# A change to a kernel

A Trainium2 kernel in raw Bass. Each change is traced through the code before it is run; then its result is given, and at the end why.

## The inputs

The reference program's inputs, by name, type and shape:

~~~text
L0_attn_x: float32 [8, 256, 128]
L0_attn_Wq: float32 [1024, 128]
L0_attn_Wk: float32 [1024, 128]
L0_attn_Wv: float32 [2048, 128]
L0_attn_Wb: float32 [16, 128]
L0_attn_Wa: float32 [16, 128]
L0_attn_A_log: float32 [16]
L0_attn_dt_bias: float32 [16]
L0_attn_Wo: float32 [128, 2048]
L0_attn_conv_q: float32 [1024, 4]
L0_attn_conv_k: float32 [1024, 4]
L0_attn_conv_v: float32 [2048, 4]
L0_ffn_weight: float32 [128, 128]
L1_attn_wq: float32 [128, 128]
L1_attn_wk: float32 [32, 128]
L1_attn_wv: float32 [32, 128]
L1_attn_wo: float32 [128, 128]
L1_ffn_Wr: float32 [8, 128]
L1_ffn_Wg: float32 [8, 512, 128]
L1_ffn_Wu: float32 [8, 512, 128]
L1_ffn_Wd: float32 [8, 128, 512]
~~~

## The kernel

This version passes the check below. Parts that the changes do not touch are left out, as marked.

~~~python
import concourse.bass as bass
from concourse import mybir
from contextlib import ExitStack
F32 = mybir.dt.float32
BF16 = mybir.dt.bfloat16
ALU = mybir.AluOpType
ACT = mybir.ActivationFunctionType
AX = mybir.AxisListType
NB, T, D = 8, 256, 128
H, DK, DV = 16, 64, 128
NE, DFF = 8, 512
NP = NB // 2
# ... lines 13 to 16 left out
NN = NP * NG
RK = 10
LAG = 9
NTL = (4 * 128 * 2 + 127 * NE) // 128
NWT = 4
# ... lines 22 to 24 left out
def program(nc, x_d, wqkv_d, conv_d, wab_d, gate_d, wo_d, sgn_d, awq_d, awk_d, awv_d, awo_d,
            wr_d, wall_d, acst_d, ident_d, bmask_d, emask_d, lmask_d, sel_d, reset_d, tri_d, amask_d, disp_d, out_d):
    with ExitStack() as ctx:
# ... lines 28 to 51 left out
        CS = SM[:, 5632:5888].rearrange("p (q k h) -> p q k h", q=NP, k=4)
        gate = SM[0:80, 6400:6405]
        EX = SM[:, 0:3072].rearrange("p (i t) -> p i t", i=6)
        ahead = nc.dram_tensor("ahead", (NP, H, 2, 2, 256), F32, kind="Internal").ap()
# ... lines 56 to 84 left out
        WT = [KQf[:, 1536 * i:1536 * i + 1536] for i in range(NWT)]
# ... lines 86 to 96 left out
        XS = WQ[:, 0:128 * NTL].rearrange("p (k d) -> p k d", d=128)
        XE = WQ[:, 2048:2048 + 128 * NTL]
# ... lines 99 to 105 left out
        EK = WQ[:, 5344:5344 + NTL]
        T84 = WQ[:, 5360:5392].rearrange("p (e k) -> p e k", e=8)
        T88 = WQ[:, 5392:5456].rearrange("p (a b) -> p a b", a=8)
        TK8 = WQ[:, 5456:5456 + 8 * NTL].rearrange("p (k e) -> p k e", e=8)
# ... lines 110 to 112 left out
        xs = nc.dram_tensor("xs", (128 * NTL, 128), F32, kind="Internal").ap()
        ys = nc.dram_tensor("ys", (128 * NTL, 128), F32, kind="Internal").ap()
        AMf = flat(AMt[:, :, :, :, :])
        HB = [AMf[:, 4096 + i * 512:4608 + i * 512] for i in range(4)]
        YS = AMf[:, 6144:6144 + 128 * NTL].rearrange("p (k d) -> p k d", d=128)
# ... lines 118 to 136 left out
        CB = sb("CB", [128, 4, 8])
# ... lines 138 to 163 left out
        s_rp, s_rd, s_re, s_ps = (sem(f"s_{n}") for n in ("rp", "rd", "re", "ps"))
        s_z, s_sc, s_xl, s_xp, s_xc, s_yc, s_yd, s_yg = (sem(f"s_{n}") for n in ("z", "sc", "xl", "xp", "xc", "yc", "yd", "yg"))
        s_wt = [sem(f"s_wt{i}") for i in range(NWT)]
        s_g, s_u, s_rg, s_h, s_dn, s_xe = (sem(f"s_{n}") for n in ("g", "u", "rg", "h", "dn", "xe"))
        def ct_of(t):
            return (1 - t % 2) * 8 + (t // 2) % 8
        def squares_of(t):
            return (et, vc)[t // 2 % 2][:, t % 2, :] if t < NK0 else kc[:, t % 2, :]
        def ky_of(t):
            return (ky, vy)[t // 2 % 2 if t < NK0 else 0][:, t % 2]
        def kc_of(t):
            return (kc, qb)[t // 2 % 2 if t < NK0 else 0][:, t % 2, :]
        def kbank(t):
            return bank[t % 2 if t < NK0 else 3 - t % 2]
        def vbank(v):
            return bank[2 * (v % 2)]
        def obank(n, hh):
            return bank[1 if hh and n < NN - 3 else 6]
        def wbank(n, hh):
            return bank[1 if hh and n < NN - 3 else 4]
        def gbank(q):
            return bank[(3, 2, 1)[q % 3]]
        def wide(b):
            return b[:, :].rearrange("p (j n) -> p j n", j=NJ)
        def mask(lv, q):
            return lmask[q, lv:lv + 1, :].to_broadcast([q.stop - q.start, NJ, 64])
        def N4(n):
            return AMt[:, n % 3].rearrange("p h b (c n) -> p (h b) c n", c=3)
        def OT(n):
            return Vt[:, n % 4].rearrange("p h t n -> p h (t n)")
        ALL = slice(0, 128)
        NORMS = [(a, p, 4 * p, 4, xT[:, p % 3, :]) for a, p in
                 (("l0", 0), ("l0", 1), ("l0", 2), ("sg", 0), ("l0", 3), ("sg", 1), ("sg", 2))]
        NORMS += [("at", 0, 0, 4, xT[:, 2, :]), ("sg", 3, 12, 4, xT[:, 0, :]), ("at", 1, 4, 4, xT[:, 2, :])]
        for p in range(NP):
            NORMS.append(("ex", p, 4 * p, 4, xT[:, (p + 1) % 2, :]))
            if p + 2 < NP:
                NORMS.append(("at", p + 2, 4 * p + 8, 4, xT[:, 2, :]))
        NI = {(a, i): k for k, (a, i, _, _, _) in enumerate(NORMS)}
        GAP = {}
        for p in range(NP):
            if p:
                GAP[NG * p + 2] = ("gates", p)
            if 1 <= p < NP - 1:
                GAP[NG * p + 7] = ("norm", ("l0", p + 1))
            if p < NP - 1:
                GAP[NG * p + 21] = ("norm", ("sg", p))
                GAP[NG * p + 22] = ("signed", p)
        for p in range(1, NP):
            GAP[NG * (p + 1)] = ("sources", p)
        GAP[NN + LAG - 1] = ("norm", ("at", 0))
        assert len(GAP) == 4 * NP - 1
        def gap(s, kind):
            k, v = GAP[s] if s in GAP else (None, None)
            return v if k == kind else None
        GROUPS = [(g, c) for g in range(4) for c in range(2)]
        BSTEPS = [(0, g, 0) for g in range(4)] + [(1, g, m0) for g in range(4) for m0 in (0, 2)]
        STEPS = [("norm", 0), ("kv", 0)] + [("q", r) for r in range(4)] + [("max", k) for k in range(12)]
        STEPS += [("turn", k) for k in range(4)] + [("exp", a) for a in range(6)] + [("sum", 0), ("exp", 6), ("pv", 0)]
        STEPS += [("exp", a) for a in range(7, 12)] + [("sum", 1), ("pv", 1), ("fin", 0)]
        DSTEPS = [(0, g, 0) for g in range(4)] + [(1, g, t) for g in range(4) for t in range(2)]
        SH, NA = 8, 40
# ... lines 226 to 234 stand in the diff
        NORM_AT = {NA * q + 33: ("at", q + 1) for q in range(NP - 1)}
        MORE = {NN + LAG: (0, 8), NN + LAG + 1: (8, 10), NN + LAG + 2: (18, 8)}
        DRAIN = 26
        def step(it, ch):
            q, i = (it - SH * ch) // NA, (it - SH * ch) % NA
            return (q,) + STEPS[i] if 0 <= q < NP and i < len(STEPS) else (0, "none", 0)
        USE5 = []
        for it in range(NIT):
            if it in NORM_EX:
                USE5.append(NORM_EX[it])
            if behind(it, R1) is not None:
                USE5.append(("router", behind(it, R1)))
            if behind(it, R3) is not None:
                USE5.append(("places", behind(it, R3)))
            for ch in range(2):
                q, kind, k = step(it, ch)
                if kind in ("kv", "sum", "fin"):
                    USE5.append((kind, 2 * q + ch, k))
            if it in NORM_AT:
                USE5.append(NORM_AT[it])
        def bank5(j):
            return bank[5] if j > 1 else bank[3]
        def bankP(q, ch):
            return bank[6 + ch] if q or ch else bank[2]
        def read5(use):
            if use[0] in ("at", "ex"):
                return s_nxT, NI[use] + 1
            if use[0] == "router":
                return s_rd, ND * use[1] + 1
            if use[0] == "places":
                return s_rd, ND * use[1] + 24
            return s_b5, len([u for u in USE5[:USE5.index(use) + 1] if u[0] in ("kv", "sum", "fin")])
        def free5(use):
            i = USE5.index(use)
            return read5(USE5[i - 1]) if i else (s_am, 6 * NN)
        NS_SET = 9
        ND = 32
        NSU = 29
        NK0 = 2 * LAG + 2
        block = ctx.enter_context(nc.Block())
        @block.sync
        def _(e):
            e.dma_start(X[:, :, :], x_d.rearrange("b (c p) d -> p (b c) d", p=128)).then_inc(l_x, 16)
            e.dma_start(ident[:, :], ident_d).then_inc(l_id, 16)
            e.dma_start(conv[:, :, :], conv_d).then_inc(l_cv, 16)
            e.dma_start(wqkv, wqkv_d).then_inc(l_wq, 16)
            e.dma_start(wab[:, :], wab_d).then_inc(l_wab, 16)
            e.dma_start(gate[:, 0:3], gate_d).then_inc(l_gate, 16)
            e.dma_start(sel[:, :], sel_d).then_inc(l_sel, 16)
            e.dma_start(emask[:, :], emask_d).then_inc(l_msk, 16)
            e.dma_start(bmask[:, :], bmask_d).then_inc(l_msk, 16)
            e.dma_start(lmask[:, :, :], lmask_d[:, 4:6, :]).then_inc(l_msk, 16)
            e.dma_start(reset, reset_d).then_inc(l_rs, 16)
            e.dma_start(wo, wo_d).then_inc(l_wo, 16)
            e.dma_start(acst[:, :], acst_d).then_inc(l_as, 16)
            e.dma_start(sgn[:, :], sgn_d).then_inc(l_as, 16)
            def lengths(p):
                e.wait_ge(s_gs, p + 1)
                for k in range(2):
                    e.dma_start(ahead[p, :, :, k, :], gn[32 * k + 32:32 * k + 48, :].rearrange("h (b t) -> h b t", b=2)).then_inc(s_row, 16)
                e.wait_ge(s_row, 32 * p + 32)
            def spread(n, i):
# ... lines 297 to 316 left out
            def weights():
                e.wait_ge(s_gk, 3 * (NN - 2))
                for dst, src in ((flat(awq), awq_d), (flat(awk), awk_d), (awv, awv_d), (wr, wr_d), (flat(tri), tri_d), (amask, amask_d),
                                 (flat(awo), awo_d)):
                    e.dma_start(dst, src).then_inc(l_aw, 16)
# ... lines 322 to 325 left out
            for k in range(0, NTL, 2):
                m = min(2, NTL - k)
                e.dma_start(xs.rearrange("(p r) d -> p r d", p=128)[:, k:k + m, :],
                            idle[:, 0:256 * m].bitcast(F32).rearrange("p (r d) -> p r d", d=128)).then_inc(s_z, 16)
            for n in range(NN):
# ... lines 331 to 335 left out
                if n == NN - 3: weights()
            e.wait_ge(s_gk, 3 * NN)
            e.dma_start(disp, disp_d).then_inc(l_dp, 16)
            def rows_in(p):
                e.wait_ge(s_sc, 128 * p + 128)
                e.wait_ge(s_xp, 4 * p)
                for b in range(4):
                    w = min(4, NTL - 4 * b)
                    e.dma_start(XS[:, 4 * b:4 * b + w, :],
                                xs[512 * b:512 * b + 128 * w, :].rearrange("(k s) d -> s k d", s=128)).then_inc(s_xl, 16)
            def result(p, k):
                e.wait_ge(s_yc, NTL * p + k + 1)
# ... lines 348 to 355 left out
            for p in range(NP):
                rows_in(p)
                for k in range(NTL):
                    result(p, k)
                    if p and k == 3: put(p - 1)
            put(NP - 1)
            e.wait_ge(s_out, 16 * NT)
        @block.tensor
        def _(e):
# ... lines 365 to 375 left out
            def gap_wait(s):
                p = gap(s, "gates")
                if p is not None:
                    e.wait_ge(s_gd, 7 * p + 2)
                key = gap(s, "norm")
                if key is not None:
                    e.wait_ge(s_nxT, NI[key] + 1)
                p = gap(s, "signed")
                if p is not None:
                    e.wait_ge(s_sgx, p + 1)
                p = gap(s, "sources")
                if p is not None:
# ... lines 388 to 619 left out
            def att(ch, it):
# ... lines 621 to 624 left out
                if kind == "kv":
                    if q:
                        e.wait_ge(s_dc[ch], 2 * q)
                    elif ch:
                        e.wait_ge(s_gn, NP)
# ... lines 630 to 725 left out
            def places(p):
                if p == 0:
                    e.wait_ge(l_dp, 16)
                e.wait_ge(s_rd, ND * p + 11)
                e.wait_ge(*free5(("places", p)))
                e.matmul(bank[5][:, 0:32], ahead_of, SEL[:, :, :].rearrange("p t e -> p (t e)"), start=True, stop=False, skip_group_check=True)
                for t in range(3):
                    e.matmul(bank[5][:, 8 * t + 8:32].rearrange("p (t e) -> p t e", e=8), all_ones,
                             SEL[:, t:t + 1, :].to_broadcast([128, 3 - t, 8]), start=False, stop=t == 2, skip_group_check=True)
                for t in range(4):
                    ins = e.matmul(bank[5][:, 32:40], all_ones, SEL[:, t, :], start=t == 0, stop=t == 3, skip_group_check=True)
                ins.then_inc(s_ps, 1)
            def turn(p):
                e.wait_ge(s_xl, 64 * p + 64)
                if p:
                    e.wait_ge(s_rg, NTL * p)
                    e.wait_ge(s_h, NTL * p)
                else:
                    e.wait_ge(s_vV, 2 * NN)
                    e.wait_ge(s_dc[0], 2)
                    e.wait_ge(*read5(("fin", 1, 0)))
                for b in range(4):
                    for k in range(4 * b, min(4 * b + 4, NTL)):
                        ins = e.transpose(bank[b][:, (k % 4) * 128:(k % 4) * 128 + 128], XS[:, k, :], ident[:, :])
                    ins.then_inc(s_xp, 1)
            def gate_mm(p, k):
                f = NTL * p + k
                if k == 0:
                    e.wait_ge(s_xc, 4 * p + 4)
                e.wait_ge(s_wt[f % NWT], 16 * (f // NWT) + 16)
                if f >= 2:
                    e.wait_ge(s_rg, f - 1)
                for jj in range(4):
                    ins = e.matmul(bank[f % 2][:, jj * 128:jj * 128 + 128], WT[f % NWT][:, jj * 128:jj * 128 + 128],
                                   XE[:, 128 * k:128 * k + 128], start=True, stop=True)
                ins.then_inc(s_g, 1)
            def up_mm(p, k):
                f = NTL * p + k
                if f >= 2:
                    e.wait_ge(s_h, f - 1)
                for jj in range(4):
                    ins = e.matmul(bank[2 + f % 2][:, jj * 128:jj * 128 + 128], WT[f % NWT][:, 512 + jj * 128:640 + jj * 128],
                                   XE[:, 128 * k:128 * k + 128], start=True, stop=True)
                ins.then_inc(s_u, 1)
            def down_mm(p, k, part):
                f = NTL * p + k
                if part[0] == 0:
                    if f:
                        e.wait_ge(s_yc, f)
                    else:
                        e.wait_ge(s_sgx, NP)
                    e.wait_ge(s_h, f + 1)
                for jj in part:
                    ins = e.matmul(bank[4][:, (f % 4) * 128:(f % 4) * 128 + 128], HB[f % 4][:, jj * 128:jj * 128 + 128],
                                   WT[f % NWT][:, 1024 + jj * 128:1152 + jj * 128], start=jj == 0, stop=jj == 3)
                if part[-1] == 3:
                    ins.then_inc(s_dn, 1)
            def expert(p, n):
                k = n // 2
                if n == 2 * NTL:
                    down_mm(p, NTL - 1, range(4))
                elif n % 2 == 0:
                    gate_mm(p, k)
                    if k: down_mm(p, k - 1, range(2))
# ... lines 790 to 795 stand in the diff
                if behind(it, R1) is not None:
                    router(behind(it, R1))
                if behind(it, R3) is not None:
                    places(behind(it, R3))
# ... lines 800 to 811 stand in the diff
            def more(s, k):
                first, n = MORE[s] if s in MORE else (0, 0)
                if k < n:
                    iteration(first + k)
            for s in range(LAG, NN + LAG + 3):
                g, i, j, w = s - LAG, s - LAG - 1, s - LAG - 2, s - LAG - 3
                has_k, has_g, has_i, has_j, has_w = LAG < s < NN, 0 <= g < NN, 0 <= i < NN, 0 <= j < NN, w >= 0
                has_p = LAG <= s < NN - 1
                if has_g: gram(g, 0)
                if g == NN: vtr(2 * g - 1)
                more(s, 0)
                if has_j: inv_a(j, 1)
                elif j < 0: fill(2)
                more(s, 1)
                if has_w: squares(w)
                more(s, 2)
                if has_g: gram(g, 1)
                if gap(s, "gates") is not None: gates(s // NG)
                if gap(s, "norm") is not None: norm(gap(s, "norm"), bank[0], s_vV, 2 * g - 1)
                if gap(s, "signed") is not None: signed_mm(gap(s, "signed"), bank[0], s_vV, 2 * g - 1)
                if gap(s, "sources") is not None: sources(gap(s, "sources"))
                if has_j: inv_b(j, 1)
                elif j < 0: fill(4)
                more(s, 3)
                if has_g: gram(g, 2)
                if 0 < g < NN: vtr(2 * g - 1)
                if has_j: inv_c(j)
                elif j < 0: fill(2)
                more(s, 4)
                if has_g: vproj(2 * g)
                if has_j: inv_d(j)
                elif j < 0: fill(2)
                if has_g: vproj(2 * g + 1)
                if has_k and s % NG == NG - 1: ksel(2 * s)
                if has_k and s % NG == NG - 1: ksel(2 * s + 1)
                if has_w: wout(w, 0)
                elif w < 0: fill(2)
                if has_j: solve1(j)
                elif j < 0: fill(2)
                more(s, 5)
                if has_k and s % NG < NG - 1: ksel(2 * s)
                if has_k and s % NG < NG - 1: ksel(2 * s + 1)
                if has_w: wout(w, 1)
                elif w < 0: fill(2)
                if has_p: kproj(2 * s + 2)
                if has_j: solve2(j)
                elif j < 0: fill(2)
                more(s, 6)
                if has_i: inv_a(i, 0)
                if has_p: kproj(2 * s + 3)
                elif has_g: fill(4)
                if has_j: solve3(j)
                elif j < 0: fill(2)
                more(s, 7)
                if has_i: inv_b(i, 0)
                if has_j: out(j, 0)
                elif j < 0: fill(2)
                more(s, 8)
                if has_g: vtr(2 * g)
                if has_j: out(j, 1)
                more(s, 9)
            for it in range(DRAIN, NIT):
                iteration(it)
                if it == DRAIN + 1:
                    norm(("sg", NP - 1), bank[5], s_yfo, NN)
                if it == DRAIN + 3:
                    signed_mm(NP - 1, bank[4], s_x, 8 * NN)
        @block.scalar
        def _(e):
# ... lines 881 to 1046 left out
            def relu(p, k):
                f = NTL * p + k
# ... lines 1049 to 1052 left out
            def ycopy(p, k):
                f = NTL * p + k
                e.wait_ge(s_dn, f + 1)
                if p:
                    e.wait_ge(s_yd, 16 * NTL * p)
                e.activation(YS[:, k, :], bank[4][:, (f % 4) * 128:(f % 4) * 128 + 128], ACT.Copy).then_inc(s_yc, 1)
            def expert(p, n):
                k = n // 2
                if n == 2 * NTL:
                    ycopy(p, NTL - 1)
# ... lines 1063 to 1070 left out
            def iteration(it):
                if it in NORM_EX:
                    norm(NORM_EX[it])
                if behind(it, R5) is not None:
                    turn(behind(it, R5))
                att(0, it)
                if it in ITEMS:
                    expert(*ITEMS[it])
                if behind(it, 2) is not None:
                    e.wait_ge(s_rd, ND * behind(it, 2) + 3)
# ... lines 1081 to 1088 left out
            for s in range(LAG, NN + LAG + 3):
# ... lines 1090 to 1099 left out
                if gap(s, "norm") is not None: norm(gap(s, "norm"))
                if gap(s, "sources") is not None: sources(gap(s, "sources"))
# ... lines 1102 to 1110 left out
                if gap(s, "gates") is not None: gates1(s // NG)
# ... lines 1112 to 1119 left out
                if gap(s, "gates") is not None: gates2(s // NG)
# ... lines 1121 to 1135 left out
            for it in range(DRAIN, NIT):
                iteration(it)
                if it == DRAIN + 1:
                    norm(("sg", NP - 1))
        @block.vector
        def _(e):
# ... lines 1142 to 1164 left out
            def norm2(key):
# ... lines 1166 to 1174 left out
                if key == ("ex", NP - 1):
                    e.wait_ge(s_sc, 128 * (NP - 1))
# ... lines 1177 to 1366 left out
                mx3 = MXf[ch].rearrange("p (y g) -> p y g", g=2)
                e.wait_ge(s_bx[ch], 12 * q + 12)
                e.tensor_scalar(MXf[ch], MXf[ch], -1.0, None, ALU.mult).then_inc(s_tp[ch], 1)
                e.wait_ge(s_tp[ch], 2 * q + 1)
                e.tensor_copy(to(0), mx3).then_inc(s_cm[ch], 1)
                e.wait_ge(s_cm[ch], 3 * q + 1)
                e.tensor_tensor(mx3, mx3, to(0), ALU.subtract).then_inc(s_tp[ch], 1)
                e.wait_ge(s_tp[ch], 2 * q + 2)
                e.tensor_copy(to(1), mx3).then_inc(s_cm[ch], 1)
                e.wait_ge(s_cm[ch], 3 * q + 2)
                e.tensor_tensor(to(2), mx3, to(1), ALU.subtract).then_inc(s_cm[ch], 1)
            def att(ch, it):
                q, kind, k = step(it, ch)
                j = 2 * q + ch
                b, b5 = bankP(q, ch), bank5(j)
                if kind == "kv":
                    if q == 0 and ch == 0:
                        e.wait_ge(s_one, 2)
                        e.wait_ge(s_vtr, 2 * NN)
                    e.wait_ge(s_ak[ch], q + 1)
                    if q:
                        e.wait_ge(s_a1[ch], 5 * q - 4)
                    e.tensor_tensor(kb[ch], b[:, :], acst[:, 4:5].to_broadcast([128, 512]), ALU.add).then_inc(s_akb[ch], 1)
                    e.wait_ge(s_akv[ch], q + 1)
                    e.tensor_copy(VZ[ch][:, :, :, 0:8], b5[:, 0:64].rearrange("p (c g d) -> p c g d", c=2, g=4)).then_inc(s_b5, 1)
                    split1(q, ch, 0)
                elif kind == "q":
                    split1(q, ch, k + 1)
                    split2(q, ch, k)
                elif kind == "max":
                    if k == 0:
                        split2(q, ch, 4)
                    c, g, m0 = BSTEPS[k]
                    per = 4 // (c + 1)
                    e.wait_ge(s_bm[ch], 12 * q + k + 1)
                    e.tensor_reduce(MX[ch][:, c, g // 2, m0:m0 + per, g % 2], b[:, :].rearrange("p (m t) -> p m t", m=per),
                                    AX.X, ALU.max).then_inc(s_bx[ch], 1)
                    if k == 11:
                        top(q, ch)
                elif kind == "turn":
                    e.wait_ge(s_ct[ch], 4 * q + k + 1)
                    q3 = QT[ch][:, k // 2, 2 * (k % 2):2 * (k % 2) + 2, :].rearrange("p m t -> p (m t)")
                    e.tensor_tensor(q3, q3, b[:, :], ALU.add).then_inc(s_cq[ch], 1)
                elif kind == "sum":
                    e.wait_ge(s_sm[ch], 2 * q + k + 1)
                    e.reciprocal(RC[ch], b5[:, :]).then_inc(s_b5, 1)
                elif kind == "pv":
                    e.wait_ge(*read5(("sum", j, k)))
                    e.wait_ge(s_dv[ch], 2 * q + k + 1)
                    if q:
                        e.wait_ge(s_eo[ch], q)
                    e.tensor_tensor(CT[ch][:, k, :], b[:, :], RC[ch], ALU.mult).then_inc(s_dc[ch], 1)
                elif kind == "fin":
                    e.wait_ge(s_eo[ch], q + 1)
                    e.tensor_tensor(X[:, 2 * j:2 * j + 2, :], X[:, 2 * j:2 * j + 2, :], b5[:, 0:256].rearrange("p (t n) -> p t n", t=2),
                                    ALU.add).then_inc(s_b5, 1)
            def router(p):
                a = ND * p
                if p == 0:
                    e.wait_ge(l_aw, 112)
                e.wait_ge(s_rp, p + 1)
                e.tensor_copy(LG[:, :, :], bank[5][:, 0:32].rearrange("p (t e) -> p t e", t=4)).then_inc(s_rd, 1)
                e.wait_ge(s_rd, a + 1)
# ... lines 1430 to 1436 stand in the diff
                e.tensor_reduce(S1[:, :], SC[:, :, :], AX.X, ALU.add).then_inc(s_rd, 1)
                e.wait_ge(s_rd, a + 4)
                e.reciprocal(S1[:, :], S1[:, :]).then_inc(s_rd, 1)
                e.wait_ge(s_rd, a + 5)
                e.tensor_tensor(SC[:, :, :], SC[:, :, :], S1[:, :].unsqueeze(2).to_broadcast([128, 4, 8]), ALU.mult).then_inc(s_rd, 1)
                e.wait_ge(s_rd, a + 6)
                other = SC[:, :, :].unsqueeze(2).to_broadcast([128, 4, 8, 8])
# ... lines 1444 to 1454 stand in the diff
                e.tensor_reduce(C, CMP, AX.X, ALU.add).then_inc(s_rd, 1)
                e.wait_ge(s_rd, a + 10)
# ... lines 1457 to 1462 stand in the diff
                e.tensor_reduce(S1[:, :], C, AX.X, ALU.add).then_inc(s_rd, 1)
                e.wait_ge(s_rd, a + 13)
                e.tensor_scalar(S1[:, :], S1[:, :], 1.1920928955078125e-07, None, ALU.add).then_inc(s_rd, 1)
                e.wait_ge(s_rd, a + 14)
                e.reciprocal(S1[:, :], S1[:, :]).then_inc(s_rd, 1)
                e.wait_ge(s_rd, a + 15)
                e.tensor_tensor(C, C, S1[:, :].unsqueeze(2).to_broadcast([128, 4, 8]), ALU.mult).then_inc(s_rd, 1)
                e.wait_ge(s_rd, a + 16)
                e.tensor_tensor(M01, R01, C.unsqueeze(1).to_broadcast([128, 2, 4, 8]), ALU.mult).then_inc(s_rd, 1)
                e.wait_ge(s_rd, a + 17)
                e.tensor_reduce(WAB[:, p % 2], M01, AX.X, ALU.add).then_inc(s_rd, 1)
            def places(p):
                a = ND * p
                pos = bank[5][:, 0:32].rearrange("p (t e) -> p t e", t=4)
                e.wait_ge(s_ps, p + 1)
                e.tensor_tensor(T84, bank[5][:, 32:40].unsqueeze(2).to_broadcast([128, 8, 4]),
                                kv128.unsqueeze(1).to_broadcast([128, 8, 4]), ALU.is_gt).then_inc(s_rd, 1)
                e.wait_ge(s_rd, a + 19)
                e.tensor_reduce(TL, T84, AX.X, ALU.add).then_inc(s_rd, 1)
                e.wait_ge(s_rd, a + 20)
                e.tensor_tensor(T88, TL.unsqueeze(1).to_broadcast([128, 8, 8]), tri[:, 0], ALU.mult).then_inc(s_rd, 1)
                e.wait_ge(s_rd, a + 21)
                e.tensor_reduce(ST8, T88, AX.X, ALU.add).then_inc(s_rd, 1)
# ... lines 1486 to 1491 stand in the diff
                e.tensor_reduce(SF, M01, AX.X, ALU.add).then_inc(s_rd, 1)
                e.wait_ge(s_rd, a + 26)
                e.tensor_copy(SLOT[:, p % 2], SF).then_inc(s_rd, 1)
                e.tensor_tensor(TK8, EN.unsqueeze(1).to_broadcast([128, NTL, 8]),
                                kvs[:, 0:NTL].unsqueeze(2).to_broadcast([128, NTL, 8]), ALU.is_le).then_inc(s_rd, 1)
                e.wait_ge(s_rd, a + 28)
                e.tensor_reduce(EK, TK8, AX.X, ALU.add).then_inc(s_rd, 1)
                e.wait_ge(s_rd, a + 29)
                e.tensor_scalar(EK, EK, NE - 1.0, 128.0, ALU.min, ALU.mult).then_inc(s_rd, 1)
                e.wait_ge(s_rd, a + 30)
                e.tensor_scalar(EK, EK, pidx, None, ALU.add).then_inc(s_rd, 1)
                e.wait_ge(s_rd, a + 31)
                e.tensor_copy(ROW[:, p % 2, 0:NTL], EK).then_inc(s_rd, 1)
            def turn(p):
                for b in range(2, 4):
                    w = 128 * min(4, NTL - 4 * b)
                    e.wait_ge(s_xp, 4 * p + b + 1)
                    e.tensor_copy(XE[:, 512 * b:512 * b + w], bank[b][:, 0:w]).then_inc(s_xc, 1)
            def hidden(p, k):
                f = NTL * p + k
                e.wait_ge(s_rg, f + 1)
                e.wait_ge(s_u, f + 1)
                if f >= 4:
                    e.wait_ge(s_dn, f - 3)
                e.tensor_tensor(HB[f % 4], bank[2 + f % 2][:, :], RG[f % 4], ALU.mult).then_inc(s_h, 1)
            def total(p):
                e.wait_ge(s_yg, 128 * p + 128)
                for a in range(2):
                    for k in range(4):
                        if a:
                            e.wait_ge(s_xe, 8 * p + k + 1)
                        t = 4 * p + k
                        e.scalar_tensor_tensor(X[:, t, :], YG[:, a, k, :], WAB[:, p % 2, a, k:k + 1], X[:, t, :],
                                               ALU.mult, ALU.add).then_inc(s_xe, 1)
            def iteration(it):
                if it + 3 in NORM_EX:
                    p = NORM_EX[it + 3][1]
                    for ch in range(2):
                        e.wait_ge(*read5(("fin", 2 * p + ch, 0)))
                    norm(("ex", p))
                if it + 1 in NORM_EX:
                    norm2(NORM_EX[it + 1])
                if it + 5 in NORM_AT:
                    norm(NORM_AT[it + 5])
                if it + 2 in NORM_AT:
                    norm2(NORM_AT[it + 2])
                att(0, it)
# ... lines 1539 to 1547 stand in the diff
                    hidden(ITEMS[it][0], ITEMS[it][1] // 2)
                att(1, it)
                if behind(it, R6) is not None:
                    total(behind(it, R6))
            def more(s, k):
                first, n = MORE[s] if s in MORE else (0, 0)
                if k < n:
                    iteration(first + k)
            e.wait_ge(l_as, 32)
            STEP_AT = {3: (0,), 4: (1,), 5: (2,), 6: (3,), 7: (4,)}
            for s in range(LAG, NN + LAG + 3):
                g, i, j, w = s - LAG, s - LAG - 1, s - LAG - 2, s - LAG - 3
                has_k, has_g, has_i, has_j, has_w = LAG < s < NN, 0 <= g < NN, 0 <= i < NN, 0 <= j < NN, w >= 0
                has_p = LAG <= s < NN - 1
                has_l, p = s % NG == 0 and LAG < s <= NN, s // NG - 1
                has_e = s % NG == NG - 1 and LAG < s < NN
                has_n = s % NG == NG - 1 and s + 1 < NN
                if has_l: lengths2(p)
                if has_k: kconv(2 * s, [0, 1])
                if has_g: am(g, 0)
                if has_g: am(g, 1)
                more(s, 0)
                if has_j: inv_p(j, 1)
                if has_k: kconv(2 * s, [2])
                more(s, 1)
                if 0 < g < NN: vfin(2 * g - 1)
                if has_g: am(g, 2)
                if has_g: am(g, 3)
                if has_w and not has_g: rms(w)
                more(s, 2)
                if gap(s, "gates") is not None: gates1(s // NG)
                if has_j: inv_y(j, 1)
                if gap(s, "signed") is not None: signed(gap(s, "signed"), bank[0])
                if has_k: kconv(2 * s + 1, [0])
                if has_w and has_g: rms(w)
                if has_k: kconv(2 * s + 1, [1])
                more(s, 3)
                if has_k: kconv(2 * s + 1, [2])
                if has_g: am(g, 4)
                if has_k: kfin(2 * s)
                if has_g: am(g, 5)
                if has_k: kfin(2 * s + 1)
                more(s, 4)
                if has_i: inv_t(i)
                if gap(s + 1, "norm") is not None: norm2(gap(s + 1, "norm"))
                if has_i: inv_0(i)
                if has_w: wout(w, 0)
                if has_e: lengths1(s // NG)
                more(s, 5)
                if has_g: vconv(2 * g)
                if has_j and has_g and not has_p: solve2(j)
                if has_w: wout(w, 1)
                if has_j and not (has_g and not has_p): solve2(j)
                more(s, 6)
                if has_i: inv_p(i, 0)
                more(s, 7)
                if LAG < s < NN and s % NG in STEP_AT:
                    for k in STEP_AT[s % NG]: gates2(s // NG, k)
                if gap(s + 2, "norm") is not None: norm(gap(s + 2, "norm"))
                if has_g: vfin(2 * g)
                if has_g: vconv(2 * g + 1)
                if has_i: inv_y(i, 0)
                more(s, 8)
                if g == NN - 1: vfin(2 * g + 1)
                more(s, 9)
            norm(("sg", NP - 1))
            for it in range(DRAIN, NIT):
                iteration(it)
                if it == DRAIN:
                    norm2(("sg", NP - 1))
                if it == DRAIN + 3:
                    signed(NP - 1, bank[4])
        @block.gpsimd
        def _(e):
# ... lines 1622 to 1648 left out
                    e.wait_ge(s_su, c)
                    e.tensor_tensor(sub[:, :, 0:k, k + 1:16], sub[:, :, 0:k, k + 1:16], tmp[:, :, 0:k, 0:15 - k],
                                    ALU.subtract).then_inc(s_su, 1)
            def masks(n):
                em = emask[:, :].rearrange("p (k t) -> p k t", k=2)
                for i in range(6):
                    e.wait_ge(s_ring[i // 4], (64 if i < 4 else 32) * (n + 1))
                    if i < 4:
                        x = EX[:, i, :].rearrange("p (k t) -> p k t", k=2)[:, :, 0:128]
                        e.tensor_tensor(x, x, em, ALU.add).then_inc(s_mk, 1)
                    else:
                        x = EX[:, i, :].rearrange("p (b k t) -> p b k t", b=2, k=2)
                        e.tensor_tensor(x, x, em.unsqueeze(1).to_broadcast([128, 2, 2, 128]), ALU.add).then_inc(s_mk, 1)
            norm(("l0", 1))
            masks(0)
            for s in range(LAG, NN + LAG + 3):
                g, w = s - LAG, s - LAG - 3
                if gap(s + 1, "norm") is not None:
                    norm(gap(s + 1, "norm"))
                if w >= 0:
                    e.wait_ge(s_r1, w + 1)
                    if w:
                        e.wait_ge(s_x, 8 * w)
                    e.tensor_tensor(RR[:, 1, :, :], RR[:, 0, :, :], nh[:, :].rearrange("p (t h) -> p t h", t=4), ALU.pow).then_inc(s_r2, 1)
                if g == NN - 1:
                    e.wait_ge(s_exp, 6 * NN)
                    e.memset(SM[:, 0:2048], 0.0).then_inc(s_one, 1)
                    e.memset(SM[:, 4608:5120], 0.0).then_inc(s_one, 1)
                if g + 1 < NN: masks(g + 1)
                if g < NN: substitute(g)
            e.wait_ge(s_r2, NN)
            def scatter(p):
                e.wait_ge(s_rd, ND * p + 27)
                e.wait_ge(s_z, 16 * ((NTL + 1) // 2))
                e.wait_ge(s_xl, 64 * p)
                for t in range(4):
                    for a in range(2):
                        e.indirect_dma_start(out=xs, out_offset=bass.IndirectOffsetOnAxis(ap=SLOT[:, p % 2, a, t:t + 1], axis=0),
                                             in_=xn[:, t, :], in_offset=None).then_inc(s_sc, 16)
            def weights(p, tiles):
                e.wait_ge(s_rd, ND * p + 32)
                for k in tiles:
                    f = NTL * p + k
                    if f >= NWT:
                        e.wait_ge(s_dn, f - NWT + 1)
                    else:
                        e.wait_ge(s_gk, 3 * NN)
                    e.indirect_dma_start(out=WT[f % NWT], out_offset=None, in_=wall_d,
                                         in_offset=bass.IndirectOffsetOnAxis(ap=ROW[:, p % 2, k:k + 1], axis=0)).then_inc(s_wt[f % NWT], 16)
            def back(p):
                e.wait_ge(s_yd, 16 * NTL * (p + 1))
                if p:
                    e.wait_ge(s_xe, 8 * p)
                for a in range(2):
                    for t in range(4):
                        e.indirect_dma_start(out=YG[:, a, t, :], out_offset=None, in_=ys,
                                             in_offset=bass.IndirectOffsetOnAxis(ap=SLOT[:, p % 2, a, t:t + 1], axis=0)).then_inc(s_yg, 16)
            for key in (("sg", NP - 1), ("at", 1)):
                norm(key)
            norm(("ex", 0))
            for p in range(NP):
                scatter(p)
                weights(p, range(0, NWT))
                if p: back(p - 1)
                if p + 2 < NP: norm(("at", p + 2))
                weights(p, range(NWT, 9))
                if p + 1 < NP: norm(("ex", p + 1))
                weights(p, range(9, NTL))
            back(NP - 1)
def kernel(**inputs):
    import numpy as np
    import concourse.bacc as _bacc
    from concourse import mybir as _mybir
    from concourse.bass_utils import run_bass_kernel_spmd as _run
    i = {k: np.asarray(v) for k, v in inputs.items()}
    c = np.ascontiguousarray
    f4 = np.float32
    r = np.arange(128)
    arrays = {
        "x": i["L0_attn_x"],
        "wqkv": np.concatenate([i["L0_attn_Wq"].T, i["L0_attn_Wk"].T, i["L0_attn_Wv"].T], axis=1),
        "conv": np.concatenate([i["L0_attn_conv_q"], i["L0_attn_conv_k"], i["L0_attn_conv_v"]]).reshape(32, 128, 4).transpose(1, 0, 2),
        "wo": i["L0_attn_Wo"].T.reshape(16, 128, 128).transpose(1, 0, 2),
        "sgn": i["L0_ffn_weight"].T,
        "awq": i["L1_attn_wq"].T.reshape(128, 2, 2, 4, 8).transpose(0, 1, 3, 2, 4).reshape(128, 128),
        "awk": i["L1_attn_wk"].T,
        "awv": i["L1_attn_wv"].T,
        "wr": i["L1_ffn_Wr"].T,
        "wall": np.concatenate([i["L1_ffn_Wg"].transpose(0, 2, 1), i["L1_ffn_Wu"].transpose(0, 2, 1),
                                i["L1_ffn_Wd"].transpose(0, 2, 1).reshape(8, 4, 128, 128).transpose(0, 2, 1, 3).reshape(8, 128, 512)],
                               axis=2).reshape(1024, 1536),
    }
    s, t = r[:, None], r[None, :]
    lm = np.zeros((128, 6, 64), f4)
    for lv in range(6):
        m = 1 << lv
        a, b = (s % 64) // m, t[:, :64] // m
        lm[:, lv, :] = (a % 2 == 1) & (b == a - 1)
    lm[:, 0, :] = (s % 2 == 0) & (t[:, :64] == s % 64 + 1)
    sel = (np.arange(30)[None, :] - 14 == s // 64).astype(f4)
    wab = np.zeros((128, 96), f4)
    gate = np.zeros((80, 3), f4)
    for o, sign in ((0, 1), (32, -1), (64, -1)):
        wab[:, o:o + 16] = i["L0_attn_Wa"].T
        gate[o:o + 16] = np.stack([i["L0_attn_A_log"], i["L0_attn_dt_bias"], np.full(16, sign, f4)], axis=1)
    wab[:, 80:96] = i["L0_attn_Wb"].T
    reset = np.ones((80, 512), f4)
    reset[:, ::256] = 0
    e = np.arange(8)
    tri = np.stack([e[None, :] < e[:, None], e[None, :] > e[:, None]]).astype(f4)
    part = np.array([[0, 0, 1, 0, 2, 1], [0, 1, 0, 2, 0, 1]])
    acst = np.zeros((128, 5), f4)
    for k in range(96):
        row = 64 * (k // 48) + k % 48
        for side in range(2):
            j = part[side, k % 48 // 8]
            acst[row, 2 * side:2 * side + 2] = [-1.0 * (j >= 1), -1.0 * (j >= 2)]
    acst[[48, 49, 50, 112, 113, 114], 4] = 1
    arrays |= {
        "acst": acst,
        "ident": np.eye(128, dtype=f4),
        "bmask": -(s % 64 // 16 == t[:, :64] // 16).astype(f4),
        "emask": np.concatenate([np.where(t <= s, f4(-1e30), f4(0)), np.where(t < s, f4(-1e30), f4(0))], axis=1),
        "lmask": lm,
        "sel": sel,
        "wab": wab,
        "gate": gate,
        "reset": reset,
        "disp": np.concatenate([s < t, np.ones((128, 128)), np.broadcast_to(np.arange(16), (128, 16)), s,
                                np.broadcast_to(128 * np.arange(4), (128, 4))], axis=1).astype(f4),
        "tri": np.broadcast_to(tri, (128, 2, 8, 8)).reshape(128, 128),
    }
    for k in ("awq", "awk"):
# ... lines 1782 to 1799 left out
~~~

## The check

Each version is built for the chip and then run in the instruction-level simulator with its race detector on. The run must end, and the outputs must be finite and agree with the reference within bounds. A version can fail by a data race, a semaphore race, a deadlock, NaN or inf, wrong values, a read of memory that it has not written, or a refusal by the build. The simulator fills memory that was never written with NaN and refuses most reads of bytes that still belong to an earlier tile. The race detector takes semaphore waits and drains, with what follows from them, as order. Queue order serves between TensorE's matmuls and transposes, except in the row-tile case below; on another engine it does not order a compute instruction's write after an earlier compute instruction's read, whatever the distance. It also counts as data races, when nothing orders them, two engines on one PSUM bank and 32-partition quadrant, reads included; two matmuls from different row tiles of one tiling mode into one bank and quadrant; and two Pool instructions in which different Q7 cores both read or both write the same 16 partitions, the cores being counted from each operand's start partition. A wait on an engine's compute instruction covers its earlier compute instructions. Most reads of SBUF or PSUM bytes last written under another tensor's name are refused, padding included.

## Change 1, to the kernel above

~~~diff
--- before.py
+++ after.py
@@ -226,9 +226,9 @@
         ITEMS = {}
         for p in range(NP):
             for k in range(2 * NTL + 1):
-                ITEMS[NA * (p + 1) + 37 + k] = (p, k)
+                ITEMS[NA * (p + 1) + 39 + k] = (p, k)
         NORM_EX = {NA * (p + 1) + 10: ("ex", p) for p in range(NP)}
-        R1, R2, R3, R4, R5, R6 = 1, 3, 6, 7, 26, 68
+        R1, R2, R3, R4, R5, R6 = 1, 3, 7, 9, 28, 70
         NIT = NA * NP + 10 + R6 + 1
         def behind(it, k):
             return NORM_EX[it - k][1] if it - k in NORM_EX else None
@@ -790,6 +790,8 @@
                 else:
                     up_mm(p, k)
                     if k: down_mm(p, k - 1, range(2, 4))
+            def idle_at(it):
+                return NA + 39 < it < NA * NP + 8 and it not in ITEMS and behind(it, R5) is None
             def iteration(it):
                 if it in NORM_EX:
                     norm(NORM_EX[it], bank[5], *free5(NORM_EX[it]))
@@ -800,12 +802,12 @@
                 if behind(it, R5) is not None:
                     turn(behind(it, R5))
                 att(0, it)
-                if 0 < it < NA + 13:
+                if 0 < it < NA + 38 or idle_at(it):
                     warm()
                 if it in ITEMS:
                     expert(*ITEMS[it])
                 att(1, it)
-                if DRAIN <= it < NA + 13:
+                if DRAIN <= it < NA + 38:
                     warm()
                 if it in NORM_AT:
                     norm(NORM_AT[it], bank[5], *free5(NORM_AT[it]))
@@ -1430,7 +1432,7 @@
                 e.tensor_reduce(S1[:, :], LG[:, :, :], AX.X, ALU.max).then_inc(s_rd, 1)
                 e.wait_ge(s_rd, a + 2)
                 e.tensor_tensor(LG[:, :, :], LG[:, :, :], S1[:, :].unsqueeze(2).to_broadcast([128, 4, 8]), ALU.subtract).then_inc(s_rd, 1)
-            def router2(p):
+            def shares(p):
                 a = ND * p
                 C = CB[:, :, :]
                 e.wait_ge(s_re, p + 1)
@@ -1444,11 +1446,15 @@
                 own = SC[:, :, :].unsqueeze(3).to_broadcast([128, 4, 8, 8])
                 e.tensor_tensor(CMP, other, own, ALU.is_ge)
                 e.tensor_tensor(CM2, other, own, ALU.is_gt).then_inc(s_rd, 1)
+            def ranks(p):
+                a = ND * p
                 e.wait_ge(s_rd, a + 7)
                 for t in range(4):
                     e.tensor_tensor(CMP[:, t], CMP[:, t], tri[:, 0], ALU.mult)
                     ins = e.tensor_tensor(CM2[:, t], CM2[:, t], tri[:, 1], ALU.mult)
                 ins.then_inc(s_rd, 1)
+            def best(p):
+                a, C = ND * p, CB[:, :, :]
                 e.wait_ge(s_rd, a + 8)
                 e.tensor_tensor(CMP, CMP, CM2, ALU.add).then_inc(s_rd, 1)
                 e.wait_ge(s_rd, a + 9)
@@ -1457,6 +1463,8 @@
                 e.tensor_scalar(R01[:, 0], C, 0.0, None, ALU.is_equal)
                 e.tensor_scalar(R01[:, 1], C, 1.0, None, ALU.is_equal)
                 e.tensor_scalar(SEL, C, 1.5, None, ALU.is_lt).then_inc(s_rd, 1)
+            def mixture(p):
+                a, C = ND * p, CB[:, :, :]
                 e.wait_ge(s_rd, a + 11)
                 e.tensor_tensor(C, SEL, SC[:, :, :], ALU.mult).then_inc(s_rd, 1)
                 e.wait_ge(s_rd, a + 12)
@@ -1486,6 +1494,8 @@
                 e.wait_ge(s_rd, a + 22)
                 e.tensor_tensor(EN, ST8, TL, ALU.add).then_inc(s_rd, 1)
                 e.scalar_tensor_tensor(SL, ST8.unsqueeze(1).to_broadcast([128, 4, 8]), 128.0, pos, ALU.mult, ALU.add).then_inc(s_rd, 1)
+            def rows(p):
+                a = ND * p
                 e.wait_ge(s_rd, a + 24)
                 e.tensor_tensor(M01, R01, SL.unsqueeze(1).to_broadcast([128, 2, 4, 8]), ALU.mult).then_inc(s_rd, 1)
                 e.wait_ge(s_rd, a + 25)
@@ -1539,9 +1549,17 @@
                 if behind(it, R1) is not None:
                     router(behind(it, R1))
                 if behind(it, R2) is not None:
-                    router2(behind(it, R2))
+                    shares(behind(it, R2))
+                if behind(it, R2 + 1) is not None:
+                    ranks(behind(it, R2 + 1))
+                if behind(it, R2 + 2) is not None:
+                    best(behind(it, R2 + 2))
+                if behind(it, R3 + 1) is not None:
+                    mixture(behind(it, R3 + 1))
                 if behind(it, R4) is not None:
                     places(behind(it, R4))
+                if behind(it, R4 + 1) is not None:
+                    rows(behind(it, R4 + 1))
                 if behind(it, R5) is not None:
                     turn(behind(it, R5))
                 if it in ITEMS and ITEMS[it][1] % 2 and ITEMS[it][1] < 2 * NTL:
~~~

### Trace

1. Hunks in order.
 - `ITEMS` start moves from +37 to +39. `R3` goes 6→7, `R4` 7→9, `R5` 26→28, `R6` 68→70. These shift the expert, `places`, `turn` and `total` trips (banks 0–5; s_rd, s_ps, s_xp, s_xc, s_xe).
 - `idle_at` is added on the TensorE side.
 - `warm()` now runs for `0 < it < NA + 38 or idle_at(it)`, and the second call for `DRAIN <= it < NA + 38`.
 - `router2` becomes `shares`, `ranks`, `best` and `mixture`. `places` loses its tail to `rows`. All touch s_rd and the small tiles SC, CMP, CM2, C, R01, SEL, M01.
 - The VectorE `iteration` calls the pieces at R2=3, 4, 5, R3+1=8, R4=9 and R4+1=10.

2. Constants. `NTL` = (1024+1016)//128 = 15, so each p has 31 items. New item trips for p=0 are 79..109, for p=1 119..149 (before: 77..107). `NORM_EX` is at 50, 90, 130, 170. `turn(0)` is at 78, `total(0)` at 120.

3. Do the split pieces keep the s_rd numbering? `router` ends at a+3. `shares` follows the exp and ends at a+7. `ranks` gives a+8, and `best` gives a+9, a+10, a+11. `mixture` runs a+12..a+18, `places` a+19..a+24, and `rows` a+25..a+32. That matches ND=32, and the order 3, 4, 5, 8, 9, 10 is the same sequence as before. TensorE `places` at trip 7 waits `ND * p + 11`, produced at trip 5. VectorE `places` at trip 9 waits `s_ps`, produced at trip 7. `C` and `a` are redefined in each piece that uses them; `rows` uses only `a`, M01, R01, SL and others. This closes.

4. Does bank 5 keep its order? `USE5` takes R1 then R3 in the order TensorE does. `places` now falls at trip 40(p+1)+17. `step` gives bank-5 uses for channel 0 at residues 1, 28, 36, 38 and for channel 1 at 9, 36, 4, 6. `NORM_AT` is at 33, `NORM_EX` at 10, the router at 11. The next user after 17 is residue 28, and `read5` for `places` (a+24) is met at residue 19. No cycle arises here.

5. Does the wider `warm()` collide with a reader? Its body is in left-out lines, so its bank and operands are not visible. In the widened first window (to trip 77), expert traffic has not begun, and `turn(0)` at 78 comes after. In idle trips 110–117 the preceding `down_mm` waited `s_h` f+1, and `hidden` itself waits `s_rg` f+1, so by then readers of banks 0–3 are done. Bank 4 would still have `ycopy` reading. Only the unseen bank or operands could make a fault, so nothing is concluded from it.

6. Does moving the items two trips later disturb the GpSimd queue? Its order for p=0 is:
 `scatter(p)`, `weights(p, range(0, NWT))`, `norm(("at", 2))`, `weights(p, range(NWT, 9))`, `norm(("ex", 1))`, `weights(p, range(9, NTL))`.
 The second group carries `if f >= NWT: e.wait_ge(s_dn, f - NWT + 1)`. First trip k=4: s_dn ≥ 1. Middle k=6: s_dn ≥ 3. Last k=8: s_dn ≥ 5. Therefore GpSimd reaches `norm(("ex", 1))` only after s_dn has reached 5.

7. When does s_dn reach 5? `down_mm` increments only `if part[-1] == 3`. For k-1=4 the second half, `range(2, 4)`, runs with `up_mm` at k=5, i.e. n=11. New trip: 79+11 = 90. Old trip: 77+11 = 88.

8. Who needs `norm(("ex", 1))`, and at which trip? VectorE runs `norm` at trip 87 (`it + 3 in NORM_EX`) and `norm2` at trip 89 (`it + 1 in NORM_EX`). The GpSimd `norm` lies between the two, as the main loop shows: VectorE `norm` for `gap(s + 2)`, GpSimd `norm` for `gap(s + 1)`, VectorE `norm2` for `gap(s + 1)`, TensorE at s. The printed GpSimd step of that kind is the `ALU.pow` on RR, whose result feeds later work. The bodies of `norm` and `norm2` are left out, but GpSimd calls `norm` for every "ex" key, which fits a three-stage chain. TensorE then runs `norm(NORM_EX[it], bank[5], ...)` at trip 90, as the first line of `iteration`, on what `norm2` wrote.

9. Can TensorE issue the n=11 matmuls of trip 90 before that norm? The body is `if it in NORM_EX: norm(...)` first, then router, places, turn, `att(0, it)`, and only then `expert(*ITEMS[it])`. TensorE's stream is in program order, so the s_dn increment to 5 sits behind the norm of ("ex", 1).

10. The ring:
 - TensorE at trip 90 waits for `norm2(("ex", 1))`.
 - VectorE at trip 89 waits in `norm2` for the GpSimd stage.
 - GpSimd is in `weights(0, range(4, 9))` at k=8, waiting for s_dn ≥ 5, with s_dn at 4.
 - s_dn = 5 comes only from TensorE's trip 90, after the norm.

 Could another increment fill s_dn? Only `down_mm` increments it, once per tile. Could any queue pass its wait? A blocked GpSimd instruction stream does not skip ahead to the norm.

11. Does the old schedule avoid it? At the old start, n=11 was trip 88, before TensorE's norm at 90 and VectorE's `norm2` at 89. `hidden(4)`, which that step needs, was at n=9, trip 86. The margin was under two trips, and the change takes two.

12. The other GpSimd norm, `("at", 3)`, follows `back(0)`, which needs `ycopy` of tile 14 at trip 109; `norm2` for it is at trip 111. This still closes. For p=1, k=8 gives f=23, s_dn ≥ 20, at trip 130, equal to `NORM_EX` for p=2, so the same ring would repeat.

13. Weighing: the s_rd split and bank 5 close, and `warm` rests on unseen lines. The ring at trips 89–90 depends on no timing, only on program order and counts, and stops every schedule before expert tile 5 finishes. The forecast is a deadlock. The residual doubt is the left-out norm bodies.

Verdict before the run: it deadlocks (chance of passing: 5 in 100).

### Result

The version deadlocked.

~~~text
DeadlockException: Deadlock detected!
simulate(): machine quiescent with 5 timeline(s) still parked — deadlock:
  Core 0: PE waits for DVE, DVE waits for PL, PL waits for PE.
  Core 0: PE is stuck at I-8191 (EventSemaphore, just before kernel.py:374): s_nxn (Sem124) is 12 and must be >= 13. DVE I-17378 (TensorScalarPtr, kernel.py:1180) would add 1, but comes 4 instructions after I-17374, where DVE is stuck; 3 more instructions would add to it.
  Core 0: DVE is stuck at I-17374 (EventSemaphore, just before kernel.py:1180): s_nrs (Sem123) is 12 and must be >= 13. PL I-20710 (TensorTensor, kernel.py:1647) would add 1, but comes 3 instructions after I-20706, where PL is stuck; 3 more instructions would add to it.
  Core 0: PL is stuck at I-20706 (RegisterMove, just before kernel.py:1714): s_dn (Sem254) is 4 and must be >= 5. PE I-8206 (Matmult, kernel.py:779) would add 1, but comes 13 instructions after I-8191, where PE is stuck; 55 more instructions would add to it.
  Core 0: ACT is stuck at I-12800 (EventSemaphore, just before kernel.py:1027): s_akb1 (Sem198) is 2 and must be >= 3. DVE I-17383 (TensorTensor, kernel.py:1391) would add 1, but comes 7 instructions after I-17374, where DVE is stuck; 1 more instruction would add to it.
  Core 0: SP is stuck at I-973 (DMACopy, kernel.py:350): s_yc (Sem243) is 4 and must be >= 5. ACT I-12805 (Activation, kernel.py:1060) would add 1, but comes 3 instructions after I-12800, where ACT is stuck; 55 more instructions would add to it.
~~~

## Trying a fix

Step 10 found this ring: PE waits for s_nxn 13, DVE for s_nrs 13, and PL in `weights(p, range(NWT, 9))` for s_dn 5. The repair must put `norm(("ex", p + 1))` before tile 8's wait; step 12's repeats share those lines.

~~~diff
--- before.py
+++ after.py
@@ -1730,7 +1730,7 @@
                 if p: back(p - 1)
                 if p + 2 < NP: norm(("at", p + 2))
-                weights(p, range(NWT, 9))
+                weights(p, range(NWT, 8))
                 if p + 1 < NP: norm(("ex", p + 1))
-                weights(p, range(9, NTL))
+                weights(p, range(8, NTL))
             back(NP - 1)
 def kernel(**inputs):
~~~

Before the norm, GpSimd now needs only s_dn 4, given at n=9, trip 88, ahead of `norm2` at 89; the later pairs keep that distance. Tile 8 is loaded after the norm and first read at n=16, trip 95. Every tile is still loaded once, in order, so the s_wt counts stand. The remaining risk is the unseen bank of the widened `warm()`, or another fault that the deadlock hid. Chance of passing: 86 in 100.

The patched version passed the check.

The pass confirms the cure: Pool's last wait before the norm is met at trip 88, ahead of `norm2` at 89. It also ran the widened `warm()` without a report; the patched version was not run on a chip. "The repair must put" is too strong: starting `ITEMS` at +37 again would also break this ring, at the cost of part of the change. `R5` would have to come down from 28 with it, because with `R5` at 28 the first `gate_mm`, at trip 77, would wait for `s_xc`, which needs TensorE's own `turn(0)` at trip 78. Neither variant was run. The patch gives up only tile 8's place ahead of the norm.

## Why change 1 failed

A wait in one engine's stream must not depend on an increment that another engine issues only after something later in the first stream. The rule comes from the code and the message. The kernel before the change kept it: n = 11 fell on trip 77 + 11 = 88, before TensorE's norm at 90. A chip would likely hang too (not run): the Trainium skill's page on debugging hangs names unsatisfiable semaphore waits as a cause.

The trace in hindsight. Steps 6 to 10 decided it, and they hold. ACT's wait for the third `s_akb1`, which channel 1's `kv` at trip 89 would give, confirms that DVE stood at trip 89.

Step 8 inferred the three-stage norm chain from left-out bodies; the waits on `s_nrs` and `s_nxn` settle the two links that the ring uses. Step 5 left the unseen body of `warm()` open, and the deadlocked run did not settle it; the patched version passed with that `warm()` in place. Step 12's repeat for p = 1 recounts correctly (f = 23, `s_dn` ≥ 20, trip 130), but the failing run never reached it. In the patched version that group ends at f = 22, `s_dn` ≥ 19, trip 128, one trip before the `norm2` at 129.

To carry over. When a change delays a producer's trips while another engine's program order stays fixed, recompute the last wait ahead of each later step there, and check that its increment is issued before anything that depends on that step, down to the call order inside one trip.
